# A change to a kernel

A Trainium2 kernel in raw Bass. Each change is traced through the code before it is run; then its result is given, and at the end why.

## The inputs

The reference program's inputs, by name, type and shape:

~~~text
x: float32 [8, 256, 128]
condB_deltat: float32 [8]
itok_B_0_15: int32 [8]
L0_cond_amplitudes: float32 [64]
L0_cond_frequencies: float32 [64]
L0_attn_ln_w: float32 [2, 128]
L0_attn_ln_b: float32 [2, 128]
L0_attn_Wk: float32 [2, 128, 128]
L0_attn_Wv: float32 [2, 128, 128]
L0_attn_Wr: float32 [2, 128, 128]
L0_attn_Wo: float32 [2, 128, 128]
L0_cond2_weight: float32 [16, 128, 128]
L0_cond2_bias: float32 [16, 128]
L0_ffn_wg: float32 [128, 8]
L0_ffn_w1: float32 [8, 128, 512]
L0_ffn_b1: float32 [8, 512]
L0_ffn_w2: float32 [8, 512, 128]
L0_ffn_b2: float32 [8, 128]
~~~

## The kernel

This version passes the check below. Parts that the changes do not touch are left out, as marked.

~~~python
from contextlib import ExitStack
import concourse.bass as bass
from concourse import mybir
ALU = mybir.AluOpType
ACT = mybir.ActivationFunctionType
AX_X = mybir.AxisListType.X
F32 = mybir.dt.float32
BF16 = mybir.dt.bfloat16
I32 = mybir.dt.int32
B, S, D = 8, 256, 128
J = 4
Q = 4
BT = B * S // Q
NL = 2
E, DFF = 8, 512
FC = DFF // D
NCAT = 16
NTOK = B * S
CAP = int(1.25 * NTOK / E)
SLOTS = E * CAP
PAIRS = E // 2
PC = 2 * CAP // 128
ROW = 2 * D + 2
GATE, TOK = 2 * D, 2 * D + 1
NOBODY = 1 << 20
DECAY = 0.95
EPS = 1e-5
NSTEP = Q * NL
P_LNW, P_LNB, P_B1, P_B2, P_BIAS = 0, NL, 2 * NL, 2 * NL + E * FC, 2 * NL + E * FC + E
NPAR = P_BIAS + NCAT
R_DT, R_AMP, R_FREQ = 0, Q, Q + 1
NROT = Q + 2
TWO_PI = 6.283185307179586
C1 = 6.28125
C2 = 0.0019340515136718750
C3 = TWO_PI - C1 - C2
PI_IN = 3.1415925
ROUND = 12582912.0
def build(nc, x, rot_par, itok, params, wqkv, w_cat, wg, w1, w2, out):
    ctx = ExitStack()
    with ctx:
        def sb(name, shape, dt=F32):
            return ctx.enter_context(nc.sbuf_tensor(name, shape, dt))
        def sem(name):
            return ctx.enter_context(nc.semaphore(name))
        slots = nc.dram_tensor("slots", (SLOTS + NTOK, ROW), F32).ap()
# ... lines 47 to 50 left out
        wt = sb("wt", [128, NL, 4, D])
        wcat = sb("wcat", [128, B, D])
        wg_sb = sb("wg_sb", [128, E])
        w1_sb = sb("w1_sb", [128, E, DFF])
        w2_sb = sb("w2_sb", [128, E, FC, D])
        identf = sb("identf", [128, 128])
        before = sb("before", [128, 128], BF16)
        upto = sb("upto", [128, 128], BF16)
        onesb = sb("onesb", [128, 128], BF16)
        decay = sb("decay", [128, BT])
        empty = sb("empty", [128, ROW])
        mhalf = sb("mhalf", [128, J])
        rank = sb("rank", [128, J, E])
        ranki = sb("ranki", [128, J, E], I32)
# ... lines 65 to 91 left out
        xn = sb("xn", [128, 2, BT])
# ... lines 93 to 98 left out
        yt = sb("yt", [128, 2, BT])
        rows = sb("rows", [128, Q, J, ROW])
        lmax = sb("lmax", [128, Q, J])
        ldif = sb("ldif", [128, Q, J, E])
        lexp = sb("lexp", [128, Q, J, E])
        lsum = sb("lsum", [128, Q, J])
        key = sb("key", [128, Q, J, E])
        kmax = sb("kmax", [128, Q, J])
        hot = sb("hot", [128, Q, J, E], BF16)
        cum = sb("cum", [128, Q, E])
        cumb = sb("cumb", [128, Q, E], BF16)
        hsum = sb("hsum", [128, Q, E])
        base = sb("base", [128, Q, J])
        sel = sb("sel", [128, Q, J, E])
        pos = sb("pos", [128, Q, J])
        ofs = sb("ofs", [128, Q, J])
        kept = sb("kept", [128, Q, J])
        slot = sb("slot", [128, Q, J], I32)
        got = sb("got", [128, PAIRS, PC, ROW])
        gt = sb("gt", [128, 2, 2 * CAP])
        hid = sb("hid", [128, 2, FC, CAP])
        ot = sb("ot", [128, 2, 2 * CAP])
        fin = sb("fin", [128, PAIRS, PC, D])
        bank = [ctx.enter_context(nc.psum_tensor(f"bank{i}", [128, 512], F32)) for i in range(8)]
        psT, psK, psV, psR, psO, psX, psY, psS = bank
        logits = psS[:, 0:J * E].rearrange("p (j e) -> p j e", j=J)
        before_ps = psS[:, 64:64 + J * E].rearrange("p (j e) -> p j e", j=J)
        x_in = [sem(f"x_in{q}") for q in range(Q)]
        rot_in, tok_in, par_in, wg_in = sem("rot_in"), sem("tok_in"), sem("par_in"), sem("wg_in")
        wt_in = [sem(f"wt_in{l}") for l in range(NL)]
        wcat_in = [sem(f"wcat_in{b}") for b in range(B)]
        w1_in = [sem(f"w1_in{i}") for i in range(PAIRS)]
        w2_in = [sem(f"w2_in{i}") for i in range(PAIRS)]
        slots_empty = sem("slots_empty")
        zeroed, ident_ok, tri_ok, consts_ok, iotas_ok = (sem("zeroed"), sem("ident_ok"), sem("tri_ok"),
                                                         sem("consts_ok"), sem("iotas_ok"))
# ... lines 135 to 139 left out
        stat_step, mv_ok, veps_ok, rstd_ok, nrm_ok, tp_ok, xn_ok = (
            sem("stat_step"), sem("mv_ok"), sem("veps_ok"), sem("rstd_ok"), sem("nrm_ok"), sem("tp_ok"), sem("xn_ok"))
        v_mm, r_mm, k_mm, vs_ok, th_ok, kv_ok, st_ok, y_ok, wo_ok, res_ok, xh_ok = (
            sem("v_mm"), sem("r_mm"), sem("k_mm"), sem("vs_ok"), sem("th_ok"), sem("kv_ok"), sem("st_ok"),
            sem("y_ok"), sem("wo_ok"), sem("res_ok"), sem("xh_ok"))
        x1_tp, x1t_ok, lin_ok, yt_ok, yrow_tp, yrow_ok, logit_ok = (
            sem("x1_tp"), sem("x1t_ok"), sem("lin_ok"), sem("yt_ok"), sem("yrow_tp"), sem("yrow_ok"), sem("logit_ok"))
        lmax_ok, ldif_ok, lexp_ok, lsum_ok, gate_ok, key_ok, kmax_ok, hot_ok = (
            sem("lmax_ok"), sem("ldif_ok"), sem("lexp_ok"), sem("lsum_ok"), sem("gate_ok"), sem("key_ok"),
            sem("kmax_ok"), sem("hot_ok"))
        base_ok, hsum_ok, cum_ok, cumb_ok, before_ok, sel_ok, pos_ok, ofs_ok, kept_ok, slot_ok = (
            sem("base_ok"), sem("hsum_ok"), sem("cum_ok"), sem("cumb_ok"), sem("before_ok"), sem("sel_ok"),
            sem("pos_ok"), sem("ofs_ok"), sem("kept_ok"), sem("slot_ok"))
        scattered, out_first = sem("scattered"), sem("out_first")
        in_got = [sem(f"in_got{i}") for i in range(PAIRS)]
        rest_got = [sem(f"rest_got{i}") for i in range(PAIRS)]
        g_tp, gt_a, gt_v, hid_mm, hid_a, hid_v, out_mm, ot_ok, o_tp, fin_ok, out_done = (
            sem("g_tp"), sem("gt_a"), sem("gt_v"), sem("hid_mm"), sem("hid_a"), sem("hid_v"), sem("out_mm"),
# ... lines 158 to 161 left out
        def hid_parts(e):
            return [FC * e + fc for fc in range(FC)]
        block = ctx.enter_context(nc.Block())
        @block.sync
        def _(sp):
            sp.dma_start(rot[:, :], rot_par).then_inc(rot_in, 16)
            sp.dma_start(xt[:, 0, :], x_q[0]).then_inc(x_in[0], 16)
            sp.dma_start(wt[:, 0, :, :], wqkv[:, 0, :, :]).then_inc(wt_in[0], 16)
            sp.dma_start(xt[:, 1, :], x_q[1]).then_inc(x_in[1], 16)
            sp.dma_start(xt[:, 2, :], x_q[2]).then_inc(x_in[2], 16)
            sp.dma_start(xt[:, 3, :], x_q[3]).then_inc(x_in[3], 16)
            sp.dma_start(wt[:, 1, :, :], wqkv[:, 1, :, :]).then_inc(wt_in[1], 16)
            sp.wait_ge(empty_ok, 2)
            for i in range(PAIRS):
# ... lines 176 to 180 left out
            for q in range(Q):
                sp.wait_ge(res_ok, Q + q + 1)
                sp.dma_start(out_q[q], rows[:, q, :, D:2 * D]).then_inc(out_first, 16)
            sp.wait_ge(scattered, 16 * Q * J)
            for i in range(PAIRS):
# ... lines 186 to 188 left out
        def _(pool):
            pool.iota(rowi[:, :], pattern=[[0, 1]], base=0, channel_multiplier=1).then_inc(iotas_ok, 1)
            pool.memset(mhalf[:, :], -0.5).then_inc(consts_ok, 1)
            pool.wait_ge(rot_in, 16)
            pool.tensor_tensor(amp[:, :], rot[:, R_AMP:R_AMP + 1].to_broadcast([128, Q]), rot[:, R_DT:R_DT + Q],
                               ALU.pow).then_inc(amp_ok, 1)
            pool.iota(cati[:, :, :], pattern=[[0, B], [1, NCAT]], base=0, channel_multiplier=0).then_inc(iotas_ok, 1)
            pool.iota(ranki[:, :, :], pattern=[[0, J], [-1, E]], base=E, channel_multiplier=0).then_inc(iotas_ok, 1)
            pool.iota(trashi[:, :, :], pattern=[[BT, Q], [1, J]], base=SLOTS, channel_multiplier=J
                      ).then_inc(iotas_ok, 1)
            pool.memset(identf[:, :], 0.0).then_inc(zeroed, 1)
            pool.wait_ge(zeroed, 1)
            pool.affine_select(out=identf[:, :], in_=identf[:, :], compare_op=ALU.not_equal, fill=1.0, base=0,
                               pattern=[[-1, 128]], channel_multiplier=1).then_inc(ident_ok, 1)
            pool.wait_ge(empty_ok, 1)
            pool.iota(empty[:, TOK:TOK + 1].bitcast(I32), pattern=[[0, 1]], base=NOBODY, channel_multiplier=0
                      ).then_inc(empty_ok, 1)
            def power(n):
                pool.wait_ge(mv_ok, J * (n + 1))
                pool.tensor_scalar(veps[:, n, :], mv[:, n, :, 1], EPS, None, ALU.add).then_inc(veps_ok, 1)
                pool.wait_ge(veps_ok, n + 1)
                if n == 0:
                    pool.wait_ge(consts_ok, 1)
                pool.tensor_tensor(rstd[:, n, :], veps[:, n, :], mhalf[:, :], ALU.pow).then_inc(rstd_ok, 1)
            def gather_maps(b):
                pool.indirect_dma_start(wcat[:, b, :], None, w_cat,
                                        bass.IndirectOffsetOnAxis(ap=wrow[:, b:b + 1], axis=0)
                                        ).then_inc(wcat_in[b], 16)
            def add_x(q):
                pool.wait_ge(res_ok, q + 1)
                pool.tensor_tensor(xh[:, q, :, :], h[:, q, :, :],
                                   xt[:, q, :].rearrange("p (j d) -> p j d", j=J), ALU.add).then_inc(xh_ok, 1)
            power(0)
            for q in range(Q):
                pool.iota(rows[:, q, :, TOK].bitcast(I32), pattern=[[1, J]], base=BT * q, channel_multiplier=J
                          ).then_inc(iotas_ok, 1)
            power(1)
            for t in (before, upto):
                pool.memset(t[:, :], 1.0).then_inc(zeroed, 1)
            pool.memset(onesb[:, :], 1.0).then_inc(consts_ok, 1)
            pool.wait_ge(zeroed, 3)
            pool.affine_select(out=before[:, :], in_=before[:, :], compare_op=ALU.is_gt, fill=0.0, base=0,
                               pattern=[[1, 128]], channel_multiplier=-1).then_inc(tri_ok, 1)
            pool.affine_select(out=upto[:, :], in_=upto[:, :], compare_op=ALU.is_ge, fill=0.0, base=0,
                               pattern=[[1, 128]], channel_multiplier=-1).then_inc(tri_ok, 1)
            power(2)
            pool.wait_ge(wrow_ok, 1)
            for b in range(B):
                gather_maps(b)
                if b == 3:
# ... lines 239 to 242 left out
            def scatter(q):
                pool.wait_ge(slot_ok, q + 1)
                pool.wait_ge(gate_ok, q + 1)
                pool.wait_ge(yrow_ok, q + 1)
                if q == 0:
                    pool.wait_ge(slots_empty, 16 * PAIRS)
                    pool.wait_ge(iotas_ok, 4 + Q)
                for j in range(J):
                    pool.indirect_dma_start(slots, bass.IndirectOffsetOnAxis(ap=slot[:, q, j:j + 1], axis=0),
                                            rows[:, q, j, :], None).then_inc(scattered, 16)
            for q in range(Q):
                scatter(q)
            pool.wait_ge(out_first, 16 * Q)
            for i in range(PAIRS):
                for c in range(PC):
                    pool.wait_ge(fin_ok, PC * i + c + 1)
                    pool.indirect_dma_start(
                        out, bass.IndirectOffsetOnAxis(ap=got[:, i, c, TOK:TOK + 1].bitcast(I32), axis=0),
                        fin[:, i, c, :], None, bounds_check=NTOK - 1, oob_is_err=False).then_inc(out_done, 16)
            pool.wait_ge(out_done, 16 * PAIRS * PC)
        @block.scalar
        def _(act):
            act.dma_start(tok_id[:, :], itok.to_broadcast([128, B])).then_inc(tok_in, 16)
            act.dma_start(par[:, :], params).then_inc(par_in, 16)
            act.dma_start(wg_sb[:, :], wg).then_inc(wg_in, 16)
# ... lines 268 to 270 left out
            for q in range(Q):
                act.wait_ge(x_in[q], 16)
                act.activation(sx[:, q, :], xt[:, q, :], ACT.Copy, scale=asn[:, q:q + 1]).then_inc(sx_ok, 1)
            def evac_xn(n):
                l = n // Q
                act.wait_ge(tp_ok, n + 1)
                if n == 0:
                    act.wait_ge(par_in, 16)
                if n >= 2:
                    act.wait_ge(r_mm, n - 1)
                act.activation(xn[:, n % 2, :].rearrange("d (p j) -> d j p", j=J),
                               psT[:, :].rearrange("d (j p) -> d j p", j=J), ACT.Identity,
                               bias=par[:, P_LNB + l:P_LNB + l + 1], scale=par[:, P_LNW + l:P_LNW + l + 1]
                               ).then_inc(xn_ok, 1)
            def evac_vr(n):
                act.wait_ge(v_mm, n + 1)
                if n >= 2:
                    act.wait_ge(kv_ok, n - 1)
                act.activation(vs[:, n % 2, :], psV[:, :], ACT.Copy, scale=0.5 * (1.0 - DECAY)).then_inc(vs_ok, 1)
                act.wait_ge(r_mm, n + 1)
                if n >= 2:
                    act.wait_ge(y_ok, n - 1)
                act.activation(th[:, n % 2, :], psR[:, :], ACT.Tanh, scale=0.5).then_inc(th_ok, 1)
            def post_x1t(q):
                act.wait_ge(x1_tp, q + 1)
                if q >= 2:
                    act.wait_ge(lin_ok, q - 1)
                act.activation(x1t[:, q % 2, :], psX[:, :], ACT.Copy).then_inc(x1t_ok, 1)
            def post_yt(q):
                act.wait_ge(lin_ok, q + 1)
                if q == 0:
                    act.wait_ge(bias_ok, 1)
                if q >= 2:
                    act.wait_ge(yrow_tp, q - 1)
                for b2 in range(2):
                    part = [t.rearrange("d (j b f) -> d b j f", j=J, b=2)[:, b2] for t in (yt[:, q % 2, :], psY[:, :])]
                    last = act.activation(part[0], part[1], ACT.Identity, bias=bias[:, 2 * q + b2:2 * q + b2 + 1])
                last.then_inc(yt_ok, 1)
            def post_rows(q):
                act.wait_ge(yrow_tp, q + 1)
                act.activation(rows[:, q, :, 0:D], psX[:, :].rearrange("p (j d) -> p j d", j=J), ACT.Copy
                               ).then_inc(yrow_ok, 1)
            def post_exp(q):
                act.wait_ge(ldif_ok, q + 1)
                act.activation(lexp[:, q, :, :], ldif[:, q, :, :], ACT.Exp).then_inc(lexp_ok, 1)
            for slot_n in range(NSTEP + 3 + 1):
                n = slot_n
                if 1 <= n <= NSTEP:
                    evac_vr(n - 1)
                if n < NSTEP:
                    evac_xn(n)
                q = n - (Q + 2)
                if 0 <= q < Q:
                    post_x1t(q)
                    post_yt(q)
                    post_exp(q)
                    post_rows(q)
            def gather_t(i):
                act.wait_ge(g_tp, i + 1)
                if i >= 2:
                    act.wait_ge(hid_mm, 2 * FC * (i - 1))
                act.activation(gt[:, i % 2, 0:512], bank[0][:, :], ACT.Copy).then_inc(gt_a, 1)
            def relu(e):
                for n in hid_parts(e)[0::2]:
                    act.wait_ge(hid_mm, n + 1)
                    if e >= 2:
                        act.wait_ge(out_mm, e - 1)
                    act.activation(hid[:, e % 2, n % FC, :], bank[2 + n % 3][:, 0:CAP], ACT.Relu,
                                   bias=par[:, P_B1 + n:P_B1 + n + 1]).then_inc(hid_a, 1)
            def out_t(e):
                act.wait_ge(out_mm, e + 1)
                if e >= 4:
                    act.wait_ge(o_tp, e // 2 - 1)
                act.activation(ot[:, (e // 2) % 2, (e % 2) * CAP:(e % 2 + 1) * CAP], bank[5][:, 0:CAP], ACT.Identity,
                               bias=par[:, P_B2 + e:P_B2 + e + 1]).then_inc(ot_ok, 1)
# ... lines 346 to 354 left out
        def _(pe):
            def transposes(n):
                pe.wait_ge(nrm_ok, n + 1)
                if n == 0:
                    pe.wait_ge(ident_ok, 1)
                else:
                    pe.wait_ge(xn_ok, n)
                for j in range(J):
                    last = pe.transpose(psT[:, j * 128:(j + 1) * 128], nrm[:, n % 2, j, :], identf[:, :])
                last.then_inc(tp_ok, 1)
            def project(n):
                l = n // Q
                if n % Q == 0:
                    pe.wait_ge(wt_in[l], 16)
                pe.wait_ge(xn_ok, n + 1)
                if n >= 1:
                    pe.wait_ge(vs_ok, n)
                pe.matmul(psV[:, :], wt[:, l, 1, :], xn[:, n % 2, :], start=True, stop=True).then_inc(v_mm, 1)
                if n >= 1:
                    pe.wait_ge(kv_ok, n)
                pe.matmul(psK[:, :], wt[:, l, 0, :], xn[:, n % 2, :], start=True, stop=True).then_inc(k_mm, 1)
                if n >= 1:
                    pe.wait_ge(th_ok, n)
                pe.matmul(psR[:, :], wt[:, l, 2, :], xn[:, n % 2, :], start=True, stop=True).then_inc(r_mm, 1)
            def mix_out(n):
                l = n // Q
                pe.wait_ge(y_ok, n + 1)
                if n >= 1:
                    pe.wait_ge(res_ok, n)
                yj = y[:, n % 2, :].rearrange("d (p j) -> d j p", j=J)
                for j in range(J):
                    last = pe.matmul(psO[:, j * 128:(j + 1) * 128], yj[:, j, :], wt[:, l, 3, :], start=True, stop=True)
                last.then_inc(wo_ok, 1)
            def post_x1(q):
                pe.wait_ge(res_ok, Q + q + 1)
                if q >= 1:
                    pe.wait_ge(yrow_ok, q)
                for j in range(J):
                    last = pe.transpose(psX[:, j * 128:(j + 1) * 128], rows[:, q, j, D:2 * D], identf[:, :])
                last.then_inc(x1_tp, 1)
            def post_linear(q):
                pe.wait_ge(x1t_ok, q + 1)
                if q >= 1:
                    pe.wait_ge(yt_ok, q)
                for b2 in range(2):
                    pe.wait_ge(wcat_in[2 * q + b2], 16)
                    part = [t.rearrange("d (j b f) -> d b j f", j=J, b=2)[:, b2] for t in (psY[:, :], x1t[:, q % 2, :])]
                    last = pe.matmul(part[0], wcat[:, 2 * q + b2, :], part[1], start=True, stop=True)
                last.then_inc(lin_ok, 1)
            def post_gate(q):
                pe.wait_ge(yt_ok, q + 1)
                if q == 0:
                    pe.wait_ge(wg_in, 16)
                else:
                    pe.wait_ge(ldif_ok, q)
                for j in range(J):
                    last = pe.matmul(logits[:, j, :], yt[:, q % 2, j * 128:(j + 1) * 128], wg_sb[:, :],
                                     start=True, stop=True)
                last.then_inc(logit_ok, 1)
                for j in range(J):
                    last = pe.transpose(psX[:, j * 128:(j + 1) * 128], yt[:, q % 2, j * 128:(j + 1) * 128],
                                        identf[:, :])
                last.then_inc(yrow_tp, 1)
            def post_before(q):
                pe.wait_ge(hot_ok, q + 1)
                if q == 0:
                    pe.wait_ge(tri_ok, 2)
                    pe.wait_ge(consts_ok, 2)
                else:
                    pe.wait_ge(cumb_ok, q)
                    pe.wait_ge(sel_ok, q)
                for j in range(J):
                    terms = [(upto if i < j else before, hot[:, q, i, :]) for i in range(J)]
                    if q:
                        terms.append((onesb, cumb[:, q - 1, :]))
                    for i, (lhsT, rhs) in enumerate(terms):
                        last = pe.matmul(before_ps[:, j, :], lhsT[:, :], rhs, start=(i == 0),
                                         stop=(i == len(terms) - 1))
                last.then_inc(before_ok, 1)
            for n in range(NSTEP + 3 + 1):
                if 0 <= n - 2 < NSTEP:
                    mix_out(n - 2)
                if n < NSTEP:
                    transposes(n)
                    project(n)
                q = n - (Q + 2)
                if 0 <= q < Q:
                    post_x1(q)
                    post_linear(q)
                    post_gate(q)
                    post_before(q)
            def gather_t(i):
                pe.wait_ge(in_got[i], 16)
                if i >= 1:
                    pe.wait_ge(gt_a, i)
                    pe.wait_ge(gt_v, i)
                for c in range(PC):
                    last = pe.transpose(bank[c // 4][:, (c % 4) * 128:(c % 4 + 1) * 128], got[:, i, c, 0:D],
                                        identf[:, :])
                last.then_inc(g_tp, 1)
            def hidden(e):
                i = e // 2
                if e % 2 == 0:
                    pe.wait_ge(w1_in[i], 16)
                    pe.wait_ge(gt_a, i + 1)
                    pe.wait_ge(gt_v, i + 1)
                for n in hid_parts(e):
                    if n >= 3:
                        pe.wait_ge(hid_v if (n - 3) % 2 else hid_a, (n - 3) // 2 + 1)
                    pe.matmul(bank[2 + n % 3][:, 0:CAP], w1_sb[:, e, (n % FC) * 128:(n % FC + 1) * 128],
                              gt[:, i % 2, (e % 2) * CAP:(e % 2 + 1) * CAP], start=True, stop=True
                              ).then_inc(hid_mm, 1)
            def outer(e):
                if e % 2 == 0:
                    pe.wait_ge(w2_in[e // 2], 16)
                if e >= 1:
                    pe.wait_ge(ot_ok, e)
                for n in hid_parts(e):
                    pe.wait_ge(hid_v if n % 2 else hid_a, n // 2 + 1)
                    last = pe.matmul(bank[5][:, 0:CAP], w2_sb[:, e, n % FC, :], hid[:, e % 2, n % FC, :],
                                     start=(n % FC == 0), stop=(n % FC == FC - 1))
                last.then_inc(out_mm, 1)
            def back(i):
                pe.wait_ge(ot_ok, 2 * i + 2)
                if i >= 1:
                    pe.wait_ge(fin_ok, PC * i)
                for c in range(PC):
                    last = pe.transpose(bank[6 + c // 4][:, (c % 4) * 128:(c % 4 + 1) * 128],
                                        ot[:, i % 2, c * 128:(c + 1) * 128], identf[:, :])
                last.then_inc(o_tp, 1)
            gather_t(0)
            hidden(0)
# ... lines 487 to 496 left out
        def _(dve):
            steps = {}
            def link(ins, s):
                steps[s.name] = steps.get(s.name, 0) + 1
                ins.then_inc(s, 1)
                dve.wait_ge(s, steps[s.name])
# ... lines 503 to 521 left out
            def rotate(q):
                half = BT // 2
                hq = h[:, q, :, :].rearrange("p j d -> p (j d)")
                dve.wait_ge(sx_ok, q + 1)
                dve.scalar_tensor_tensor(hq[:, 0:half], xt[:, q, 0:half], ac[:, q:q + 1], sx[:, q, half:BT],
                                         ALU.mult, ALU.subtract)
                dve.scalar_tensor_tensor(hq[:, half:BT], xt[:, q, half:BT], ac[:, q:q + 1], sx[:, q, 0:half],
                                         ALU.mult, ALU.add).then_inc(h_ok, 1)
            def norm_stats(n):
                q = n % Q
                if n < Q:
                    dve.wait_ge(h_ok, q + 1)
                else:
                    dve.wait_ge(res_ok, q + 1)
                for j in range(J):
                    dve.bn_stats(stats[:, n, j, :], h[:, q, j, :]).then_inc(stat_step, 1)
                for j in range(J):
                    dve.wait_ge(stat_step, J * n + j + 1)
                    dve.bn_aggr(mv[:, n, j, :], stats[:, n, j, :]).then_inc(mv_ok, 1)
            def normalize(n):
                dve.wait_ge(rstd_ok, n + 1)
                if n >= 2:
                    dve.wait_ge(tp_ok, n - 1)
                for j in range(J):
                    last = dve.tensor_scalar(nrm[:, n % 2, j, :], h[:, n % Q, j, :], mv[:, n, j, 0:1],
                                             rstd[:, n, j:j + 1], ALU.subtract, ALU.mult)
                last.then_inc(nrm_ok, 1)
            def times(n):
                dve.wait_ge(k_mm, n + 1)
                dve.wait_ge(vs_ok, n + 1)
                dve.tensor_tensor(kv[:, n % 2, :], psK[:, :], vs[:, n % 2, :], ALU.mult).then_inc(kv_ok, 1)
            def scan(n):
                dve.wait_ge(kv_ok, n + 1)
                if n == 0:
                    dve.wait_ge(tables_ok, 2)
                dve.tensor_tensor_scan(st[:, n % 2, :], decay[:, :], kv[:, n % 2, :], 0.0, ALU.mult, ALU.add
                                       ).then_inc(st_ok, 1)
            def gate_y(n):
                dve.wait_ge(st_ok, n + 1)
                dve.wait_ge(th_ok, n + 1)
                if n >= 2:
                    dve.wait_ge(wo_ok, n - 1)
                dve.scalar_tensor_tensor(y[:, n % 2, :], th[:, n % 2, :], 1.0, st[:, n % 2, :], ALU.add, ALU.mult
                                         ).then_inc(y_ok, 1)
            def residual(n):
                q = n % Q
                dve.wait_ge(wo_ok, n + 1)
                ps = psO[:, :].rearrange("p (j d) -> p j d", j=J)
                if n < Q:
                    dve.tensor_tensor(h[:, q, :, :], ps, h[:, q, :, :], ALU.add).then_inc(res_ok, 1)
                else:
                    dve.wait_ge(xh_ok, q + 1)
                    dve.tensor_tensor(rows[:, q, :, D:2 * D], ps, xh[:, q, :, :], ALU.add).then_inc(res_ok, 1)
            def tables():
                dve.memset(decay[:, :], DECAY).then_inc(tables_ok, 1)
                dve.wait_ge(tables_ok, 1)
                dve.memset(decay[:, :].rearrange("p (b t) -> p b t", b=2)[:, :, 0:1], 0.0).then_inc(tables_ok, 1)
            def category():
                dve.wait_ge(iotas_ok, 4)
                dve.wait_ge(tok_in, 16)
                dve.tensor_copy(rowf[:, :], rowi[:, :])
                dve.tensor_copy(catf[:, :, :], cati[:, :, :])
                dve.tensor_copy(rank[:, :, :], ranki[:, :, :])
                dve.tensor_copy(trash[:, :, :], trashi[:, :, :])
                link(dve.tensor_copy(idf[:, :], tok_id[:, :]), cat_step)
                dve.tensor_scalar(wrow[:, :], idf[:, :], float(D), rowf[:, 0:1], ALU.mult, ALU.add
                                  ).then_inc(wrow_ok, 1)
                link(dve.tensor_tensor(cat_hot[:, :, :], catf[:, :, :],
                                       idf[:, :].unsqueeze(2).to_broadcast([128, B, NCAT]), ALU.is_equal), cat_step)
                dve.wait_ge(par_in, 16)
                link(dve.tensor_tensor(cat_sel[:, :, :], cat_hot[:, :, :],
                                       par[:, P_BIAS:P_BIAS + NCAT].unsqueeze(1).to_broadcast([128, B, NCAT]),
                                       ALU.mult), cat_step)
                dve.tensor_reduce(bias[:, :], cat_sel[:, :, :], AX_X, ALU.add).then_inc(bias_ok, 1)
            def gate(q):
                dve.wait_ge(logit_ok, q + 1)
                link(dve.tensor_reduce(lmax[:, q, :], logits, AX_X, ALU.max), lmax_ok)
                dve.tensor_tensor(ldif[:, q, :, :], logits, lmax[:, q, :].unsqueeze(2).to_broadcast([128, J, E]),
                                  ALU.subtract).then_inc(ldif_ok, 1)
                dve.wait_ge(ldif_ok, q + 1)
                link(dve.scalar_tensor_tensor(key[:, q, :, :], ldif[:, q, :, :], 0.0, rank[:, :, :],
                                              ALU.is_ge, ALU.mult), key_ok)
                link(dve.tensor_reduce(kmax[:, q, :], key[:, q, :, :], AX_X, ALU.max), kmax_ok)
                dve.tensor_tensor(hot[:, q, :, :], key[:, q, :, :],
                                  kmax[:, q, :].unsqueeze(2).to_broadcast([128, J, E]), ALU.is_equal
                                  ).then_inc(hot_ok, 1)
                dve.scalar_tensor_tensor(base[:, q, :], kmax[:, q, :], -float(CAP), trash[:, q, :],
                                         ALU.mult, ALU.subtract).then_inc(base_ok, 1)
                dve.wait_ge(hot_ok, q + 1)
                if q + 1 < Q:
                    link(dve.tensor_reduce(hsum[:, q, :], hot[:, q, :, :].rearrange("p j e -> p e j"), AX_X, ALU.add),
                         hsum_ok)
                    if q:
                        dve.tensor_tensor(cum[:, q, :], cum[:, q - 1, :], hsum[:, q, :], ALU.add).then_inc(cum_ok, 1)
                    else:
                        dve.tensor_copy(cum[:, q, :], hsum[:, q, :]).then_inc(cum_ok, 1)
                    dve.wait_ge(cum_ok, q + 1)
                    dve.tensor_copy(cumb[:, q, :], cum[:, q, :]).then_inc(cumb_ok, 1)
                dve.wait_ge(lexp_ok, q + 1)
                link(dve.tensor_reduce(lsum[:, q, :], lexp[:, q, :, :], AX_X, ALU.add), lsum_ok)
                dve.reciprocal(rows[:, q, :, GATE], lsum[:, q, :]).then_inc(gate_ok, 1)
            def place(q):
                dve.wait_ge(before_ok, q + 1)
                link(dve.tensor_tensor(sel[:, q, :, :], before_ps, hot[:, q, :, :], ALU.mult), sel_ok)
                link(dve.tensor_reduce(pos[:, q, :], sel[:, q, :, :], AX_X, ALU.add), pos_ok)
                dve.wait_ge(base_ok, q + 1)
                link(dve.scalar_tensor_tensor(ofs[:, q, :], pos[:, q, :], float(SLOTS), base[:, q, :],
                                              ALU.add, ALU.add), ofs_ok)
                link(dve.scalar_tensor_tensor(kept[:, q, :], pos[:, q, :], float(CAP), ofs[:, q, :],
                                              ALU.is_lt, ALU.mult), kept_ok)
                dve.tensor_tensor(slot[:, q, :], kept[:, q, :], trash[:, q, :], ALU.add).then_inc(slot_ok, 1)
            for n in range(NSTEP + 3 + 1):
                if n < Q:
                    rotate(n)
                if n < NSTEP:
                    norm_stats(n)
                if n == 0:
                    tables()
                if 0 <= n - 1 < NSTEP:
                    times(n - 1)
                if n < NSTEP:
                    normalize(n)
                if n == 0:
                    category()
                if 0 <= n - 1 < NSTEP:
                    scan(n - 1)
                if 0 <= n - 2 < NSTEP:
                    residual(n - 2)
                if 0 <= n - 1 < NSTEP:
                    gate_y(n - 1)
                q = n - (Q + 2)
                if 0 <= q < Q:
                    gate(q)
                    place(q)
            def gather_t(i):
                dve.wait_ge(g_tp, i + 1)
                if i >= 2:
                    dve.wait_ge(hid_mm, 2 * FC * (i - 1))
                dve.tensor_copy(gt[:, i % 2, 512:2 * CAP], bank[1][:, 0:2 * CAP - 512]).then_inc(gt_v, 1)
            def relu(e):
                for n in hid_parts(e)[1::2]:
                    dve.wait_ge(hid_mm, n + 1)
                    if e >= 2:
                        dve.wait_ge(out_mm, e - 1)
                    dve.tensor_scalar(hid[:, e % 2, n % FC, :], bank[2 + n % 3][:, 0:CAP],
                                      par[:, P_B1 + n:P_B1 + n + 1], 0.0, ALU.add, ALU.max).then_inc(hid_v, 1)
            def finish(i):
                dve.wait_ge(o_tp, i + 1)
                dve.wait_ge(rest_got[i], 16)
                for c in range(PC):
                    dve.scalar_tensor_tensor(fin[:, i, c, :], bank[6 + c // 4][:, (c % 4) * 128:(c % 4 + 1) * 128],
                                             got[:, i, c, GATE:GATE + 1], got[:, i, c, D:2 * D], ALU.mult, ALU.add
                                             ).then_inc(fin_ok, 1)
# ... lines 675 to 682 left out
def kernel(**inputs):
# ... lines 684 to 687 left out
    def cols(v):
        return v.reshape(-1, D).T
    laid = {
        "x": a["x"].reshape(Q * 128, BT),
        "rot_par": np.concatenate([
            np.repeat(a["condB_deltat"].reshape(Q, 2).T, S // J, axis=0),
            np.tile(a["L0_cond_amplitudes"], 2)[:, None],
            np.tile(a["L0_cond_frequencies"], 2)[:, None]], axis=1),
# ... lines 696 to 707 left out
    for name, v in laid.items():
        v = np.ascontiguousarray(v)
        arrays[name] = v
        args.append(nc.dram_tensor(name, v.shape, mybir.dt.from_np(v.dtype), kind="ExternalInput").ap())
    out = nc.dram_tensor("out", (NTOK, D), F32, kind="ExternalOutput").ap()
# ... lines 713 to 716 left out
~~~

## The check

Each version is built for the chip and then run in the instruction-level simulator with its race detector on. The run must end, and the outputs must be finite and agree with the reference within bounds. A version can fail by a data race, a semaphore race, a deadlock, NaN or inf, wrong values, a read of memory that it has not written, or a refusal by the build. The simulator fills memory that was never written with NaN and refuses most reads of bytes that still belong to an earlier tile.

## Change 1, to the kernel above

~~~diff
--- before.py
+++ after.py
@@ -26,6 +26,7 @@
 DECAY = 0.95
 EPS = 1e-5
 NSTEP = Q * NL
+TURNS = NSTEP + 2 + Q
 P_LNW, P_LNB, P_B1, P_B2, P_BIAS = 0, NL, 2 * NL, 2 * NL + E * FC, 2 * NL + E * FC + E
 NPAR = P_BIAS + NCAT
 R_DT, R_AMP, R_FREQ = 0, Q, Q + 1
@@ -55,7 +56,7 @@
         w2_sb = sb("w2_sb", [128, E, FC, D])
         identf = sb("identf", [128, 128])
         before = sb("before", [128, 128], BF16)
-        upto = sb("upto", [128, 128], BF16)
+        identb = sb("identb", [128, 128], BF16)
         onesb = sb("onesb", [128, 128], BF16)
         decay = sb("decay", [128, BT])
         empty = sb("empty", [128, ROW])
@@ -105,9 +106,6 @@
         key = sb("key", [128, Q, J, E])
         kmax = sb("kmax", [128, Q, J])
         hot = sb("hot", [128, Q, J, E], BF16)
-        cum = sb("cum", [128, Q, E])
-        cumb = sb("cumb", [128, Q, E], BF16)
-        hsum = sb("hsum", [128, Q, E])
         base = sb("base", [128, Q, J])
         sel = sb("sel", [128, Q, J, E])
         pos = sb("pos", [128, Q, J])
@@ -147,8 +145,8 @@
         lmax_ok, ldif_ok, lexp_ok, lsum_ok, gate_ok, key_ok, kmax_ok, hot_ok = (
             sem("lmax_ok"), sem("ldif_ok"), sem("lexp_ok"), sem("lsum_ok"), sem("gate_ok"), sem("key_ok"),
             sem("kmax_ok"), sem("hot_ok"))
-        base_ok, hsum_ok, cum_ok, cumb_ok, before_ok, sel_ok, pos_ok, ofs_ok, kept_ok, slot_ok = (
-            sem("base_ok"), sem("hsum_ok"), sem("cum_ok"), sem("cumb_ok"), sem("before_ok"), sem("sel_ok"),
+        base_ok, before_ok, sel_ok, pos_ok, ofs_ok, kept_ok, slot_ok = (
+            sem("base_ok"), sem("before_ok"), sem("sel_ok"),
             sem("pos_ok"), sem("ofs_ok"), sem("kept_ok"), sem("slot_ok"))
         scattered, out_first = sem("scattered"), sem("out_first")
         in_got = [sem(f"in_got{i}") for i in range(PAIRS)]
@@ -219,17 +217,16 @@
                 pool.tensor_tensor(xh[:, q, :, :], h[:, q, :, :],
                                    xt[:, q, :].rearrange("p (j d) -> p j d", j=J), ALU.add).then_inc(xh_ok, 1)
             power(0)
+            pool.wait_ge(ident_ok, 1)
             for q in range(Q):
                 pool.iota(rows[:, q, :, TOK].bitcast(I32), pattern=[[1, J]], base=BT * q, channel_multiplier=J
                           ).then_inc(iotas_ok, 1)
             power(1)
-            for t in (before, upto):
-                pool.memset(t[:, :], 1.0).then_inc(zeroed, 1)
+            pool.memset(before[:, :], 1.0).then_inc(zeroed, 1)
+            pool.tensor_copy(identb[:, :], identf[:, :]).then_inc(consts_ok, 1)
             pool.memset(onesb[:, :], 1.0).then_inc(consts_ok, 1)
-            pool.wait_ge(zeroed, 3)
+            pool.wait_ge(zeroed, 2)
             pool.affine_select(out=before[:, :], in_=before[:, :], compare_op=ALU.is_gt, fill=0.0, base=0,
-                               pattern=[[1, 128]], channel_multiplier=-1).then_inc(tri_ok, 1)
-            pool.affine_select(out=upto[:, :], in_=upto[:, :], compare_op=ALU.is_ge, fill=0.0, base=0,
                                pattern=[[1, 128]], channel_multiplier=-1).then_inc(tri_ok, 1)
             power(2)
             pool.wait_ge(wrow_ok, 1)
@@ -277,7 +274,7 @@
                 if n == 0:
                     act.wait_ge(par_in, 16)
                 if n >= 2:
-                    act.wait_ge(r_mm, n - 1)
+                    act.wait_ge(k_mm, n - 1)
                 act.activation(xn[:, n % 2, :].rearrange("d (p j) -> d j p", j=J),
                                psT[:, :].rearrange("d (j p) -> d j p", j=J), ACT.Identity,
                                bias=par[:, P_LNB + l:P_LNB + l + 1], scale=par[:, P_LNW + l:P_LNW + l + 1]
@@ -308,23 +305,24 @@
                 last.then_inc(yt_ok, 1)
             def post_rows(q):
                 act.wait_ge(yrow_tp, q + 1)
-                act.activation(rows[:, q, :, 0:D], psX[:, :].rearrange("p (j d) -> p j d", j=J), ACT.Copy
+                act.activation(rows[:, q, :, 0:D], psY[:, :].rearrange("p (j d) -> p j d", j=J), ACT.Copy
                                ).then_inc(yrow_ok, 1)
             def post_exp(q):
                 act.wait_ge(ldif_ok, q + 1)
                 act.activation(lexp[:, q, :, :], ldif[:, q, :, :], ACT.Exp).then_inc(lexp_ok, 1)
-            for slot_n in range(NSTEP + 3 + 1):
-                n = slot_n
-                if 1 <= n <= NSTEP:
-                    evac_vr(n - 1)
-                if n < NSTEP:
-                    evac_xn(n)
-                q = n - (Q + 2)
-                if 0 <= q < Q:
-                    post_x1t(q)
-                    post_yt(q)
-                    post_exp(q)
-                    post_rows(q)
+            for t in range(TURNS):
+                if 0 <= t - 8 < Q:
+                    post_yt(t - 8)
+                if 0 <= t - 1 < NSTEP:
+                    evac_vr(t - 1)
+                if 0 <= t - 8 < Q:
+                    post_rows(t - 8)
+                if t < NSTEP:
+                    evac_xn(t)
+                if 0 <= t - 7 < Q:
+                    post_x1t(t - 7)
+                if 0 <= t - 9 < Q:
+                    post_exp(t - 9)
             def gather_t(i):
                 act.wait_ge(g_tp, i + 1)
                 if i >= 2:
@@ -371,11 +369,11 @@
                     pe.wait_ge(vs_ok, n)
                 pe.matmul(psV[:, :], wt[:, l, 1, :], xn[:, n % 2, :], start=True, stop=True).then_inc(v_mm, 1)
                 if n >= 1:
+                    pe.wait_ge(th_ok, n)
+                pe.matmul(psR[:, :], wt[:, l, 2, :], xn[:, n % 2, :], start=True, stop=True).then_inc(r_mm, 1)
+                if n >= 1:
                     pe.wait_ge(kv_ok, n)
                 pe.matmul(psK[:, :], wt[:, l, 0, :], xn[:, n % 2, :], start=True, stop=True).then_inc(k_mm, 1)
-                if n >= 1:
-                    pe.wait_ge(th_ok, n)
-                pe.matmul(psR[:, :], wt[:, l, 2, :], xn[:, n % 2, :], start=True, stop=True).then_inc(r_mm, 1)
             def mix_out(n):
                 l = n // Q
                 pe.wait_ge(y_ok, n + 1)
@@ -388,14 +386,14 @@
             def post_x1(q):
                 pe.wait_ge(res_ok, Q + q + 1)
                 if q >= 1:
-                    pe.wait_ge(yrow_ok, q)
+                    pe.wait_ge(x1t_ok, q)
                 for j in range(J):
                     last = pe.transpose(psX[:, j * 128:(j + 1) * 128], rows[:, q, j, D:2 * D], identf[:, :])
                 last.then_inc(x1_tp, 1)
             def post_linear(q):
                 pe.wait_ge(x1t_ok, q + 1)
                 if q >= 1:
-                    pe.wait_ge(yt_ok, q)
+                    pe.wait_ge(yrow_ok, q)
                 for b2 in range(2):
                     pe.wait_ge(wcat_in[2 * q + b2], 16)
                     part = [t.rearrange("d (j b f) -> d b j f", j=J, b=2)[:, b2] for t in (psY[:, :], x1t[:, q % 2, :])]
@@ -412,37 +410,44 @@
                                      start=True, stop=True)
                 last.then_inc(logit_ok, 1)
                 for j in range(J):
-                    last = pe.transpose(psX[:, j * 128:(j + 1) * 128], yt[:, q % 2, j * 128:(j + 1) * 128],
+                    last = pe.transpose(psY[:, j * 128:(j + 1) * 128], yt[:, q % 2, j * 128:(j + 1) * 128],
                                         identf[:, :])
                 last.then_inc(yrow_tp, 1)
             def post_before(q):
+                if q == 0:
+                    pe.wait_ge(tri_ok, 1)
+                    pe.wait_ge(consts_ok, 3)
+                else:
+                    pe.wait_ge(sel_ok, q)
+                for n in range(q * J):
+                    pe.matmul(before_ps[:, :, :], onesb[:, :],
+                              hot[:, n // J, n % J, :].unsqueeze(1).to_broadcast([128, J, E]),
+                              start=(n == 0), stop=False)
                 pe.wait_ge(hot_ok, q + 1)
-                if q == 0:
-                    pe.wait_ge(tri_ok, 2)
-                    pe.wait_ge(consts_ok, 2)
-                else:
-                    pe.wait_ge(cumb_ok, q)
-                    pe.wait_ge(sel_ok, q)
-                for j in range(J):
-                    terms = [(upto if i < j else before, hot[:, q, i, :]) for i in range(J)]
-                    if q:
-                        terms.append((onesb, cumb[:, q - 1, :]))
-                    for i, (lhsT, rhs) in enumerate(terms):
-                        last = pe.matmul(before_ps[:, j, :], lhsT[:, :], rhs, start=(i == 0),
-                                         stop=(i == len(terms) - 1))
+                for j in range(J):
+                    last = pe.matmul(before_ps[:, :, :], before[:, :],
+                                     hot[:, q, j, :].unsqueeze(1).to_broadcast([128, J, E]),
+                                     start=(q == 0 and j == 0), stop=(j == J - 1))
+                    if j + 1 < J:
+                        pe.matmul(before_ps[:, j + 1:J, :], identb[:, :],
+                                  hot[:, q, j, :].unsqueeze(1).to_broadcast([128, J - 1 - j, E]),
+                                  start=False, stop=False, skip_group_check=True)
                 last.then_inc(before_ok, 1)
-            for n in range(NSTEP + 3 + 1):
-                if 0 <= n - 2 < NSTEP:
-                    mix_out(n - 2)
-                if n < NSTEP:
-                    transposes(n)
-                    project(n)
-                q = n - (Q + 2)
-                if 0 <= q < Q:
-                    post_x1(q)
-                    post_linear(q)
-                    post_gate(q)
-                    post_before(q)
+            for t in range(TURNS):
+                if 0 <= t - 3 < NSTEP:
+                    mix_out(t - 3)
+                if 0 <= t - 8 < Q:
+                    post_linear(t - 8)
+                if 0 <= t - 1 < NSTEP:
+                    project(t - 1)
+                if 0 <= t - 8 < Q:
+                    post_gate(t - 8)
+                if t < NSTEP:
+                    transposes(t)
+                if 0 <= t - 7 < Q:
+                    post_x1(t - 7)
+                if 0 <= t - 9 < Q:
+                    post_before(t - 9)
             def gather_t(i):
                 pe.wait_ge(in_got[i], 16)
                 if i >= 1:
@@ -593,66 +598,97 @@
                                        par[:, P_BIAS:P_BIAS + NCAT].unsqueeze(1).to_broadcast([128, B, NCAT]),
                                        ALU.mult), cat_step)
                 dve.tensor_reduce(bias[:, :], cat_sel[:, :, :], AX_X, ALU.add).then_inc(bias_ok, 1)
-            def gate(q):
+            def gate_max(q):
                 dve.wait_ge(logit_ok, q + 1)
-                link(dve.tensor_reduce(lmax[:, q, :], logits, AX_X, ALU.max), lmax_ok)
+                dve.tensor_reduce(lmax[:, q, :], logits, AX_X, ALU.max).then_inc(lmax_ok, 1)
+            def gate_dif(q):
+                dve.wait_ge(lmax_ok, q + 1)
                 dve.tensor_tensor(ldif[:, q, :, :], logits, lmax[:, q, :].unsqueeze(2).to_broadcast([128, J, E]),
                                   ALU.subtract).then_inc(ldif_ok, 1)
+            def gate_key(q):
                 dve.wait_ge(ldif_ok, q + 1)
-                link(dve.scalar_tensor_tensor(key[:, q, :, :], ldif[:, q, :, :], 0.0, rank[:, :, :],
-                                              ALU.is_ge, ALU.mult), key_ok)
-                link(dve.tensor_reduce(kmax[:, q, :], key[:, q, :, :], AX_X, ALU.max), kmax_ok)
+                dve.scalar_tensor_tensor(key[:, q, :, :], ldif[:, q, :, :], 0.0, rank[:, :, :],
+                                         ALU.is_ge, ALU.mult).then_inc(key_ok, 1)
+            def gate_first(q):
+                dve.wait_ge(key_ok, q + 1)
+                dve.tensor_reduce(kmax[:, q, :], key[:, q, :, :], AX_X, ALU.max).then_inc(kmax_ok, 1)
+            def gate_hot(q):
+                dve.wait_ge(kmax_ok, q + 1)
                 dve.tensor_tensor(hot[:, q, :, :], key[:, q, :, :],
                                   kmax[:, q, :].unsqueeze(2).to_broadcast([128, J, E]), ALU.is_equal
                                   ).then_inc(hot_ok, 1)
                 dve.scalar_tensor_tensor(base[:, q, :], kmax[:, q, :], -float(CAP), trash[:, q, :],
                                          ALU.mult, ALU.subtract).then_inc(base_ok, 1)
+            def gate_sum(q):
+                dve.wait_ge(lexp_ok, q + 1)
+                dve.tensor_reduce(lsum[:, q, :], lexp[:, q, :, :], AX_X, ALU.add).then_inc(lsum_ok, 1)
+            def gate_value(q):
+                dve.wait_ge(lsum_ok, q + 1)
+                dve.reciprocal(rows[:, q, :, GATE], lsum[:, q, :]).then_inc(gate_ok, 1)
+            def place_sel(q):
+                dve.wait_ge(before_ok, q + 1)
                 dve.wait_ge(hot_ok, q + 1)
-                if q + 1 < Q:
-                    link(dve.tensor_reduce(hsum[:, q, :], hot[:, q, :, :].rearrange("p j e -> p e j"), AX_X, ALU.add),
-                         hsum_ok)
-                    if q:
-                        dve.tensor_tensor(cum[:, q, :], cum[:, q - 1, :], hsum[:, q, :], ALU.add).then_inc(cum_ok, 1)
-                    else:
-                        dve.tensor_copy(cum[:, q, :], hsum[:, q, :]).then_inc(cum_ok, 1)
-                    dve.wait_ge(cum_ok, q + 1)
-                    dve.tensor_copy(cumb[:, q, :], cum[:, q, :]).then_inc(cumb_ok, 1)
-                dve.wait_ge(lexp_ok, q + 1)
-                link(dve.tensor_reduce(lsum[:, q, :], lexp[:, q, :, :], AX_X, ALU.add), lsum_ok)
-                dve.reciprocal(rows[:, q, :, GATE], lsum[:, q, :]).then_inc(gate_ok, 1)
-            def place(q):
-                dve.wait_ge(before_ok, q + 1)
-                link(dve.tensor_tensor(sel[:, q, :, :], before_ps, hot[:, q, :, :], ALU.mult), sel_ok)
-                link(dve.tensor_reduce(pos[:, q, :], sel[:, q, :, :], AX_X, ALU.add), pos_ok)
+                dve.tensor_tensor(sel[:, q, :, :], before_ps, hot[:, q, :, :], ALU.mult).then_inc(sel_ok, 1)
+            def place_pos(q):
+                dve.wait_ge(sel_ok, q + 1)
+                dve.tensor_reduce(pos[:, q, :], sel[:, q, :, :], AX_X, ALU.add).then_inc(pos_ok, 1)
+            def place_ofs(q):
+                dve.wait_ge(pos_ok, q + 1)
                 dve.wait_ge(base_ok, q + 1)
-                link(dve.scalar_tensor_tensor(ofs[:, q, :], pos[:, q, :], float(SLOTS), base[:, q, :],
-                                              ALU.add, ALU.add), ofs_ok)
-                link(dve.scalar_tensor_tensor(kept[:, q, :], pos[:, q, :], float(CAP), ofs[:, q, :],
-                                              ALU.is_lt, ALU.mult), kept_ok)
+                dve.scalar_tensor_tensor(ofs[:, q, :], pos[:, q, :], float(SLOTS), base[:, q, :],
+                                         ALU.add, ALU.add).then_inc(ofs_ok, 1)
+            def place_kept(q):
+                dve.wait_ge(ofs_ok, q + 1)
+                dve.scalar_tensor_tensor(kept[:, q, :], pos[:, q, :], float(CAP), ofs[:, q, :],
+                                         ALU.is_lt, ALU.mult).then_inc(kept_ok, 1)
+            def place_slot(q):
+                dve.wait_ge(kept_ok, q + 1)
                 dve.tensor_tensor(slot[:, q, :], kept[:, q, :], trash[:, q, :], ALU.add).then_inc(slot_ok, 1)
-            for n in range(NSTEP + 3 + 1):
-                if n < Q:
-                    rotate(n)
-                if n < NSTEP:
-                    norm_stats(n)
-                if n == 0:
+            for t in range(TURNS + 1):
+                att, summed, mixed = t < NSTEP, 0 <= t - 3 < NSTEP, 0 <= t - 2 < NSTEP
+                gated, placed = 0 <= t - 9 < Q, 0 <= t - 10 < Q
+                if t < Q:
+                    rotate(t)
+                if placed:
+                    place_sel(t - 10)
+                if gated:
+                    gate_max(t - 9)
+                if att:
+                    norm_stats(t)
+                if t == 0:
+                    category()
+                if t == 1:
                     tables()
-                if 0 <= n - 1 < NSTEP:
-                    times(n - 1)
-                if n < NSTEP:
-                    normalize(n)
-                if n == 0:
-                    category()
-                if 0 <= n - 1 < NSTEP:
-                    scan(n - 1)
-                if 0 <= n - 2 < NSTEP:
-                    residual(n - 2)
-                if 0 <= n - 1 < NSTEP:
-                    gate_y(n - 1)
-                q = n - (Q + 2)
-                if 0 <= q < Q:
-                    gate(q)
-                    place(q)
+                if placed:
+                    place_pos(t - 10)
+                if gated:
+                    gate_dif(t - 9)
+                if summed:
+                    residual(t - 3)
+                if placed:
+                    place_ofs(t - 10)
+                if gated:
+                    gate_key(t - 9)
+                if mixed:
+                    times(t - 2)
+                if placed:
+                    place_kept(t - 10)
+                if gated:
+                    gate_first(t - 9)
+                if att:
+                    normalize(t)
+                if placed:
+                    place_slot(t - 10)
+                if gated:
+                    gate_hot(t - 9)
+                if mixed:
+                    scan(t - 2)
+                if gated:
+                    gate_sum(t - 9)
+                if mixed:
+                    gate_y(t - 2)
+                if gated:
+                    gate_value(t - 9)
             def gather_t(i):
                 dve.wait_ge(g_tp, i + 1)
                 if i >= 2:
~~~

### Trace

1. The diff, hunk by hunk:
 - `TURNS = NSTEP + 2 + Q` = 8+2+4 = 14.
 - `upto` becomes `identb` (bf16); `cum`, `cumb`, `hsum` and their semaphores go.
 - Pool: a wait on `ident_ok`, a copy `identf` to `identb`, `zeroed` now reaches 2, `consts_ok` 3, `tri_ok` 1.
 - `evac_xn` waits `k_mm` in place of `r_mm`; `project` runs V, R, K.
 - `post_rows` reads psY; the row transposes write psY; the waits of `post_x1` and `post_linear` are swapped to match.
 - `post_before` is rewritten: onesb terms for older quarters ahead of the `hot_ok` wait, then `before` and `identb` terms.
 - The ACT, PE and DVE loops are re-staggered; `gate` and `place` are split into pieces.

2. Pool constants. `identf` is filled by `affine_select` with `ident_ok`; `pool.wait_ge(ident_ok, 1)` stands before `pool.tensor_copy(identb...)`, so the read is ordered. Both operands are SBUF, legal for this engine. `consts_ok` counts mhalf, identb, onesb = 3, and PE waits 3. `zeroed` counts identf, before = 2, matching the new wait. These counts agree.

3. Does the new sum still count earlier tokens? Token order is p*J + j. Old: `upto` for i<j, `before` for the rest. New: `before` for all i into all columns j, plus `identb` of quarter-row j into columns j+1..3. Since upto = before + identity, the sums match. Older quarters: onesb times each hot[:, n//J, n%J] for n < q*J, equal to onesb times cumb. For q=0: 0 onesb terms, start on j=0; q=1: 4; q=3: 12, start on n=0.

4. Do the has_written bits survive? The first matmul has start=True over all 32 columns, so every later one adds. `post_gate` also uses start=True in psS, but PE runs `post_before` without a gap, and the PSUM page of the Trainium skill puts PSUM writes in issue order. The stop falls on `before`, j=3, where no identb term follows. Values hold.

5. Projection order. K is now the last reader of xn, and `evac_xn(n)` waits k_mm >= n-1, i.e. project(n-2), which used the same half. psR is guarded by th_ok n, psK by kv_ok n, psV by vs_ok n. Closed by `pe.wait_ge(kv_ok, n)` ahead of K.

6. psX and psY. For q=1: `post_x1(1)` waits x1t_ok 1, the ACT read of psX for q=0. `post_linear(1)` waits yrow_ok 1, the ACT read of psY after the transposes. The transposes into psY in `post_gate` follow yt_ok q+1, when both halves have been read. psX now has one reader and psY two, each released.

7. Deadlock over turn t. PE: mix_out(t-3) needs gate_y(t-3) and residual(t-4), both DVE turn t-1. post_linear(t-8) needs post_x1t(t-8), ACT turn t-1. project(t-1) needs times(t-2), DVE turn t, which needs k_mm from PE turn t-1; the DVE's residual(t-3) ahead of it needs mix_out(t-3), first in PE's turn. post_gate(t-8) needs post_yt(t-8), first in ACT's turn, and gate_dif(t-9), early in DVE's turn. transposes(t) need normalize(t), which sits after times. DVE gate_sum(t-9) needs post_exp(t-9) at the end of ACT's turn, whose predecessors need only DVE work placed earlier. No cycle.

8. Pool side in lines 239 to 242 is left out. residual(0) moves from turn 2 to turn 3, but there it stands before normalize(3); any add_x order that let the earlier loop run still finds residual(t-3) ahead of normalize(t). `tables()` at t=1 precedes scan(0) at t=2, and category at t=0 waits only for loads and four iotas issued before power(0).

9. Last turns: post_gate(3) at t=11, post_exp(3) and post_before(3) at t=12, place_slot(3) at t=13; DVE runs to t=14. All pieces get their four trips.

10. Bank psS holds logits (columns 0 to 31) and before_ps (64 to 95), on all four quadrants. The Trainium skill's PSUM page says a TensorE write and a VectorE read of one bank and quadrant collide even at disjoint columns. The earlier post_before waited hot_ok q+1 before any matmul, so the logits reads of q were over. Now the onesb matmuls run ahead of `pe.wait_ge(hot_ok, q + 1)`. What orders them with gate_max(q) and gate_dif(q)?

11. q=0: range(0) is empty, so hot_ok 1 comes first. q=1, t=10: PE first runs post_gate(2), which waits `ldif_ok` 2, i.e. gate_dif(1) is over. Then sel_ok 1 and four onesb matmuls: no logits read is open, and gate_max(2) waits logit_ok 3 and stands in DVE turn 11 behind place_sel(1), which needs before_ok 2. q=2, t=11: post_gate(3) waits ldif_ok 3, so gate_dif(2) is over. Ordered again.

12. q=3, t=12: `0 <= t - 8 < Q` gives 4, false, so no post_gate stands in the turn. mix_out(9), project(11), transposes(12) and post_x1(5) are also out of range. PE comes from post_before(2) straight to `pe.wait_ge(sel_ok, 3)` and then the 12 onesb matmuls into psS. On the DVE, turn 12 begins with place_sel(2), which raises sel_ok to 3, then gate_max(3) with logit_ok already 4 from t=11. So sel_ok 3 releases PE just as the DVE starts reading logits from psS, and gate_dif(3) reads them again later. Nothing before hot_ok 4 makes PE wait for either read.

13. Other psS pairs. place_sel(q) against post_gate(q+2): ldif_ok q+2 comes from gate_dif(q+1), behind place_sel(q) in the same DVE turn, so that pair is ordered. Only the last quarter is open.

14. Weighing: arithmetic, bits, counts and progress hold. One fault stands: the onesb matmuls of post_before(3) write psS with no order against gate_max(3) and gate_dif(3) reading that bank. The columns are disjoint, so values would survive a check by bytes; by bank it is a conflict, and the release makes overlap nearly sure. The forecast is a data race by PSUM bank conflict in turn 12.

Verdict before the run: it fails with a data race (chance of passing: 14 in 100).

### Result

The version failed with a data race.

~~~text
PsumBankConflict: PSUM bank conflict (core 0): PE WRITE(bank7) and the earlier DVE READ(bank7) both use PSUM bank 7, partitions 0-31, and nothing orders them: the earlier instruction is DVE instruction #196 and engine PE is only synchronized with DVE instructions through #195.
Prior Instruction I-1398 : DVE TensorReduce wait:S[logit_ok]>=4 out=[dt.float32@lmax_set+12:[[16, 128], [1, 4]]] in=[dt.float32@bank7_set:[[512, 128], [8, 4], [1, 8]]] op=AluOpType.max axis=AxisListType.X  update:S[lmax_ok]++1
Current Instruction I-802 :  PE Matmult wait:S[sel_ok]>=3 out=[dt.float32@bank7_set+64:[[512, 128], [1, 32]]] in=[dt.bfloat16@hot_set:[[128, 128], [0, 4], [1, 8]], dt.bfloat16@onesb_set:[[128, 128], [1, 128]]] start_tensor_calc=True stop_tensor_calc=False tile_size=(128, 128) tile_position=(0, 0) 
~~~

## Trying a fix

Step 12 found it: in bank7, I-802, the first onesb matmul of post_before(3), waits only for sel_ok 3, while I-1398, DVE #196 and gate_max(3), reads logits after logit_ok 4; PE knows the DVE through #195. This repair orders both logits reads ahead of the early matmuls, keeping these ahead of hot_ok.

~~~diff
--- before.py
+++ after.py
@@ -420,4 +420,5 @@
                 else:
                     pe.wait_ge(sel_ok, q)
+                    pe.wait_ge(ldif_ok, q + 1)
                 for n in range(q * J):
                     pe.matmul(before_ps[:, :, :], onesb[:, :],
~~~

gate_dif(3) waits for lmax_ok 4 before it raises ldif_ok to 4, so the new wait orders both reads before I-802. For q=1 and q=2, post_gate(q + 1) already waited for the same count. Progress holds: gate_dif(3) needs logit_ok 4 and, through place_sel(2), before_ok 3, both from PE turn 11. Four increments match the largest wait. The remaining risk is a fault in the later expert stage or in left-out lines that the stop hid. Chance of passing: 90 in 100.

The patched version passed the check.

The run confirms that the `ldif_ok` wait orders both `logits` reads before the early matmuls; the patched version was not run on a chip. It cures the fault. For q=1 and q=2 it adds no order. In quarter 3 it gives up the overlap of the `onesb` matmuls with `gate_max(3)` and `gate_dif(3)`, but they stay ahead of `hot_ok`. The same wait under `q == Q - 1` alone would also do.

## Why change 1 failed

The rule is from the message and the PSUM page of the Trainium skill: a TensorE write and a VectorE read of one bank and quadrant must not overlap, even at disjoint columns. In the passing kernel `pe.wait_ge(hot_ok, q + 1)` stood before every matmul of `post_before(q)`, and so after both `logits` reads. On a chip an overlap raises `PSUM_COLLISION`, and the reader mostly gets wrong data (not run).

The trace in hindsight. Step 12 decided it and holds, as do the recounts: 0, 4, 8 and 12 `onesb` matmuls, `consts_ok` 3, `zeroed` 2, TURNS 14.

The trace also put `gate_dif(3)` in the conflict. The message names only the reduce; the code leaves both unordered, and the patched version orders both with one wait. It keeps the sum of step 3 and the turn order of step 7, so its pass supports them in the simulator. Step 8 rested partly on left-out Pool lines.

To carry over. When matmuls are moved ahead of a wait, look for reads and writes by other engines anywhere in the same PSUM bank and quadrants that the wait was covering, and test the last trip, where a neighbouring stage that happened to wait for them no longer runs.
